# A change to a kernel

A Trainium2 kernel in Tile for eight cores. Each change is traced through the code before it is run; then its result is given, and at the end why.

## The inputs

From the reference program:

~~~python
kernel_name = 'mk_sandwich_d1_jaxref_r8_681cf9'
_drawn_inputs = setup_float32
def setup_float32(seed: int=0):
    np.random.seed(seed)
    _w = jnp.asarray
    def _L0_attn_setup():
        import jax, jax.numpy as jnp
        import numpy as np
        H = 16
        NB = 64
        NH = 6
        key = jax.random.key(0)
        k = jax.random.split(key, 6)
        E = 128
        B, S = (2, 256)
        return {'x': jax.random.normal(k[0], (B, S, E), jnp.float32), 'Wq': jax.random.normal(k[1], (E, E), jnp.float32) * E ** (-0.5), 'bq': jax.random.normal(k[2], (E,), jnp.float32) * 0.02, 'Wv': jax.random.normal(k[3], (E, E), jnp.float32) * E ** (-0.5), 'bv': jax.random.normal(k[4], (E,), jnp.float32) * 0.02, 'hyperplanes': jax.random.normal(k[5], (E // H + 1, NH), jnp.float32)}
    _L0_attn_in = _L0_attn_setup()
    def _L0_ffn_setup():
        import jax, jax.numpy as jnp
        import numpy as np
        D_IN, D_HID = (128, 512)
        def _ternary(key, shape):
            return jax.random.randint(key, shape, -1, 2).astype(jnp.float32)
        def _tlin(x, w, s):
            return jnp.einsum('bsi,oi->bso', x, w) * s
        key = jax.random.key(0)
        ks = jax.random.split(key, 12)
        inv = lambda fan: 1.0 / np.sqrt(fan).astype(np.float32)
        return {'x': jax.random.normal(ks[0], (4, 256, D_IN), dtype=jnp.float32), 'w1_w': _ternary(ks[1], (D_HID, D_IN)), 'w1_s': jax.random.uniform(ks[2], (D_HID,), dtype=jnp.float32) * inv(D_IN), 'w2_w': _ternary(ks[3], (D_HID, D_IN)), 'w2_s': jax.random.uniform(ks[4], (D_HID,), dtype=jnp.float32) * inv(D_IN), 'h1_w': _ternary(ks[5], (D_HID, D_HID)), 'h1_s': jax.random.uniform(ks[6], (D_HID,), dtype=jnp.float32) * inv(D_HID), 'h2_w': _ternary(ks[7], (D_HID, D_HID)), 'h2_s': jax.random.uniform(ks[8], (D_HID,), dtype=jnp.float32) * inv(D_HID), 'w3_w': _ternary(ks[9], (D_IN, D_HID)), 'w3_s': jax.random.uniform(ks[10], (D_IN,), dtype=jnp.float32) * inv(D_HID)}
    _L0_ffn_in = _L0_ffn_setup()
    _d = {'L0_attn_x': _L0_attn_in['x'], 'L0_attn_Wq': _L0_attn_in['Wq'], 'L0_attn_bq': _L0_attn_in['bq'], 'L0_attn_Wv': _L0_attn_in['Wv'], 'L0_attn_bv': _L0_attn_in['bv'], 'L0_attn_hyperplanes': _L0_attn_in['hyperplanes'], 'L0_ffn_w1_w': _L0_ffn_in['w1_w'], 'L0_ffn_w1_s': _L0_ffn_in['w1_s'], 'L0_ffn_w2_w': _L0_ffn_in['w2_w'], 'L0_ffn_w2_s': _L0_ffn_in['w2_s'], 'L0_ffn_h1_w': _L0_ffn_in['h1_w'], 'L0_ffn_h1_s': _L0_ffn_in['h1_s'], 'L0_ffn_h2_w': _L0_ffn_in['h2_w'], 'L0_ffn_h2_s': _L0_ffn_in['h2_s'], 'L0_ffn_w3_w': _L0_ffn_in['w3_w'], 'L0_ffn_w3_s': _L0_ffn_in['w3_s']}
    _x0 = _d['L0_attn_x']
    _d['L0_attn_x'] = jax.random.normal(jax.random.fold_in(jax.random.key(0), 1), (16, 512, 128), dtype=_x0.dtype)
    del _x0
    return _d
def setup_float32(seed=0):
    import zlib
    import numpy as np
    out = dict(_drawn_inputs(seed))
    spreads = {}
    factors = {'L0_attn_bv': 3.199}
    for name, (base, spread) in spreads.items():
        noise = np.random.default_rng([zlib.crc32(name.encode()), seed]).standard_normal(out[name].shape)
        drawn = base * np.exp(spread * noise) if base else spread * noise
        out[name] = jnp.asarray(drawn.astype(out[name].dtype))
    for name, factor in factors.items():
        out[name] = (out[name] * factor).astype(out[name].dtype)
    return out
def setup_inputs():
    return {k: jnp.asarray(v).astype(jnp.bfloat16) for k, v in setup_float32(0).items()}
~~~

## The kernel

This version passes the check below.

~~~python
import math
from concourse import mybir
import concourse.bass as bass
ALU = mybir.AluOpType
AF = mybir.ActivationFunctionType
AX = mybir.AxisListType
BF = mybir.dt.bfloat16
F32 = mybir.dt.float32
NB_ = 2
NT = 4
NH = 16
EPS = 1e-5
BETA = math.sqrt(62.0 / math.sqrt(128.0))
def input_shard_spec():
    return {"L0_attn_x": (("core_a", "core_b", "hbm"), None, None)}
def kernel(tc, ins, outs):
    nc = tc.nc
    x_in = ins["L0_attn_x"]
    out = outs[0]
    from contextlib import ExitStack
    with ExitStack() as st:
        cp = st.enter_context(tc.sbuf_pool(name="const", bufs=1))
        wp = st.enter_context(tc.sbuf_pool(name="work", bufs=2))
        pp = st.enter_context(tc.psum_pool(name="ps", bufs=1))
        dp = st.enter_context(tc.tile_pool(name="dram", bufs=1, space=bass.MemoryType.DRAM))
        def psS(dt=F32):
            return pp.tile([128, 512 if dt == F32 else 1024], dt, name="s", bufs=7)
        def psM(dt=F32):
            return pp.tile([128, 512 if dt == F32 else 1024], dt, name="m", bufs=1)
        nc.scalar.preload_act_table_set("natural_log_exp_and_others")
        x_sb = cp.tile([128, NB_, NT, 128], BF, name="x_sb")
        wqv = cp.tile([128, 2, 128], BF, name="wqv")
        nc.sync.dma_start(out=x_sb[:, 0], in_=x_in[0, :, :].rearrange("(p i) e -> p i e", i=NT))
        nc.scalar.dma_start(out=wqv[:, 0], in_=ins["L0_attn_Wq"][:, :])
        nc.sync.dma_start(out=wqv[:, 1], in_=ins["L0_attn_Wv"][:, :])
        hyp = cp.tile([9, 6], BF, name="hyp")
        bqc = cp.tile([128, 1], BF, name="bqc")
        bvB = cp.tile([128, 128], BF, name="bvB")
        nc.scalar.dma_start(out=hyp[:], in_=ins["L0_attn_hyperplanes"][:, :])
        nc.sync.dma_start(out=bqc[:], in_=ins["L0_attn_bq"][:].unsqueeze(1))
        nc.sync.dma_start(out=x_sb[:, 1], in_=x_in[1, :, :].rearrange("(p i) e -> p i e", i=NT))
        nc.sync.dma_start(out=bvB[:], in_=ins["L0_attn_bv"][:].partition_broadcast(128))
        ident = cp.tile([128, 128], BF, name="ident")
        nc.gpsimd.memset(ident[:], 0.0)
        nc.gpsimd.affine_select(out=ident[:], in_=ident[:], compare_op=ALU.not_equal, fill=1.0, base=0,
                                pattern=[[-1, 128]], channel_multiplier=1)
        id4 = ident[:].rearrange("p (r k) -> p r k", r=4)
        idg = ident[:].rearrange("p (d g r) -> p g r d", g=4, r=4)
        ones = cp.tile([128, 128], BF, name="ones")
        nc.vector.memset(ones[:], 1.0)
        x_w = cp.tile([128, 512], BF, name="x_w")
        nc.vector.memset(x_w[:], 0.0)
        cst = cp.tile([128, 8], F32, name="cst")
        for col, val in ((0, EPS), (1, math.log(BETA)), (2, 0.0), (3, -0.5)):
            nc.vector.memset(cst[:, col:col + 1], val)
        cmat = cp.tile([128, 128], BF, name="cmat")
        nc.vector.tensor_scalar(cmat[:], ident[:], -1.0 / 128.0, None, ALU.add)
        SelL = cp.tile([128, 2, 4, 4, 32], BF, name="SelL")
        SelR = cp.tile([128, 2, 4, 4, 32], BF, name="SelR")
        selm = cp.tile([16, 4, 4, 32], BF, name="selm")
        w6 = cp.tile([128, 6], BF, name="w6")
        Vp = cp.tile([128, NB_ * NT, NH, 32], BF, name="Vp")
        bm = cp.tile([128, 16], BF, name="bm")
        HB = cp.tile([128, 16, 6], BF, name="HB")
        pw = cp.tile([96, 16], BF, name="pw")
        thr = cp.tile([96, 1], F32, name="thr")
        bq = cp.tile([128, 1], F32, name="bq")
        lones = cp.tile([128, 1], F32, name="lones")
        hmask = cp.tile([128, 1], F32, name="hmask")
        selbv = cp.tile([128, 4, 4, 9], BF, name="selbv")
        wh = cp.tile([128, 256], BF, name="wh")
        wl = cp.tile([128, 128], BF, name="wl")
        rep8 = cp.tile([8, 8, 16], BF, name="rep8")
        perm = cp.tile([128, 8, 16], BF, name="perm")
        hrep = cp.tile([9, 16, 6], BF, name="hrep")
        O = cp.tile([128, NB_ * NT, 128], F32, name="O")
        x1 = cp.tile([128, NB_ * NT, 128], F32, name="x1")
        def consts_0():
            nc.vector.tensor_scalar(cmat[:], ident[:], -1.0 / 128.0, None, ALU.add)
            with nc.allow_low_precision(reason="one nonzero term"):
                nc.vector.tensor_reduce(out=bm[:], in_=ident[:].rearrange("p (d h) -> p h d", d=8), axis=AX.X, op=ALU.add)
            nc.vector.tensor_reduce(out=lones[:], in_=id4[:, :, 24:25], axis=AX.XY, op=ALU.add)
            nc.vector.tensor_reduce(out=hmask[:], in_=id4[:, :, 0:8], axis=AX.XY, op=ALU.add)
            nc.vector.tensor_scalar(hmask[:], hmask[:], 1.0 / 62.0, None, ALU.mult)
            nc.vector.tensor_copy(perm[:], ident[:].rearrange("p (h d) -> p d h", d=8))
            nc.vector.tensor_copy(rep8[:], ident[0:8, 0:8].unsqueeze(2).to_broadcast([8, 8, 16]))
            for n in range(6):
                nc.vector.memset(w6[:, n:n + 1], float(2 ** n))
            nc.gpsimd.memset(SelL[:], 0.0)
            pwt = cp.tile([96, 16, 6], BF, name="pwt")
            nc.gpsimd.tensor_tensor(pwt[:], ident[0:96, 0:96].rearrange("p (h n) -> p h n", n=6),
                                    w6[0:96].unsqueeze(1).to_broadcast([96, 16, 6]), ALU.mult)
            for c in (0, 1):
                nc.gpsimd.tensor_copy(SelL[:, 0, :, :, 8 * c:8 * c + 8], idg)
            nc.gpsimd.tensor_copy(SelL[:, 1, :, :, 16:24], idg)
            nc.gpsimd.memset(SelR[:], 0.0)
            for c in (0, 2):
                nc.gpsimd.tensor_copy(SelR[:, 0, :, :, 8 * c:8 * c + 8], idg)
            nc.gpsimd.tensor_copy(SelR[:, 1, :, :, 8:16], idg)
            nc.gpsimd.memset(selm[:], 0.0)
            nc.gpsimd.tensor_copy(selm[:, :, :, 24], ident[0:16, 0:16].rearrange("p (g r) -> p g r", g=4))
            nc.gpsimd.memset(one_row[:], 1.0)
            init_ones(0)
            init_ones(1)
            nc.gpsimd.memset(Vp[:, 0:NT], 0.0)
            nc.gpsimd.memset(Vp[:, 0:NT, :, 8:9], 1.0)
            return pwt
        def warm(n):
            ps = psM()
            for _ in range(n):
                nc.tensor.matmul(ps[:], lhsT=ones[:], rhs=x_w[:], start=True, stop=True)
        def consts_w():
            tp = psS(BF)
            for j in range(2):
                nc.tensor.transpose(tp[:, 128 * j:128 * j + 128], wqv[:, j], ident[:])
            wT = wp.tile([128, 256], BF, name="wT", bufs=1)
            nc.scalar.copy(wT[:, 0:128].rearrange("p (d h) -> p d h", d=8), tp[:, 0:128].rearrange("p (h d) -> p d h", d=8))
            nc.vector.tensor_copy(wT[:, 128:256], tp[:, 128:256])
            yield
            ps = psS()
            nc.tensor.matmul(ps[:, 0:256], lhsT=cmat[:], rhs=wT[:], start=True, stop=True)
            nc.scalar.copy(wh[:], ps[:, 0:256])
            yield
            nc.vector.tensor_tensor(wl[:], ps[:, 0:128], wh[:, 0:128], ALU.subtract)
        def consts_a():
            nc.vector.tensor_copy(hrep[:], hyp[:].unsqueeze(1).to_broadcast([9, 16, 6]))
            ps = psS()
            nc.tensor.matmul(ps[:, 0:6], lhsT=rep8[:].rearrange("p d h -> p (d h)"), rhs=hyp[0:8, :],
                             start=True, stop=True, skip_group_check=True)
            nc.tensor.matmul(ps[0:96, 6:7], lhsT=hrep[:].rearrange("p h n -> p (h n)"), rhs=ident[0:9, 8:9],
                             start=True, stop=True, skip_group_check=True)
            nc.vector.tensor_tensor(HB[:], bm[:].unsqueeze(2).to_broadcast([128, 16, 6]),
                                    ps[:, 0:6].unsqueeze(1).to_broadcast([128, 16, 6]), ALU.mult)
            nc.tensor.matmul(ps[:, 8:9], lhsT=perm[:].rearrange("p d h -> p (d h)"), rhs=bqc[:], start=True, stop=True, skip_group_check=True)
            nc.vector.tensor_scalar(bq[:], ps[:, 8:9], BETA, None, ALU.mult)
            nc.vector.tensor_scalar(thr[:], ps[0:96, 6:7], -BETA, None, ALU.mult)
        def consts_b():
            sb4 = selbv[:, :, :, 0:8]
            nc.gpsimd.tensor_tensor(sb4, bvB[:].rearrange("p (g r d) -> p g r d", g=4, r=4),
                                    id4[:, :, 8:9].unsqueeze(1).to_broadcast([128, 4, 4, 8]), ALU.mult)
            nc.gpsimd.tensor_tensor(sb4, sb4, id4[:, :, 0:8].unsqueeze(1).to_broadcast([128, 4, 4, 8]), ALU.add)
            nc.gpsimd.tensor_copy(selbv[:, :, :, 8], id4[:, :, 8].unsqueeze(1).to_broadcast([128, 4, 4]))
            nc.gpsimd.memset(Vp[:, NT:], 0.0)
            nc.gpsimd.memset(Vp[:, NT:, :, 8:9], 1.0)
        def layernorm_stats(src, nt, name, bias_col, use_pool=False):
            mv = wp.tile([128, nt, 2], F32, name=name + "mv")
            stt = wp.tile([128, nt, 6], F32, name=name + "st")
            for i in range(nt):
                nc.vector.bn_stats(stt[:, i], src(i))
            for i in range(nt):
                nc.vector.bn_aggr(mv[:, i], stt[:, i])
            rs = wp.tile([128, nt], F32, name=name + "rs")
            if use_pool:
                ve = wp.tile([128, nt], F32, name=name + "ve")
                nc.gpsimd.tensor_scalar(ve[:], mv[:, :, 1], EPS, None, ALU.add)
                nc.gpsimd.tensor_tensor(rs[:], ve[:], cst[:, 3:4].to_broadcast([128, nt]), ALU.pow)
            else:
                ln = wp.tile([128, nt], F32, name=name + "ln")
                nc.scalar.activation(ln[:], mv[:, :, 1], AF.Ln, bias=cst[:, 0:1])
                nc.scalar.activation(rs[:], ln[:], AF.Exp, bias=cst[:, bias_col:bias_col + 1], scale=-0.5)
            return mv, rs
        st_b = [dict(L=[None] * 4, R=[None] * 4, H=[None] * 4) for _ in range(NB_)]
        bk_dram = [dp.tile([16, 512], BF, name="bkd%d" % b) for b in range(NB_)]
        Lt = [cp.tile([128, 4, 512], BF, name="Lt%d" % b) for b in range(NB_)]
        Rt = [cp.tile([128, 4, 512], BF, name="Rt%d" % b) for b in range(NB_)]
        Ht = [cp.tile([128, 4, 512], BF, name="Ht%d" % b) for b in range(NB_)]
        one_row = cp.tile([16, 512], BF, name="one_row")
        dL = [dp.tile([32, 16, 512], BF, name="dL%d" % b) for b in range(NB_)]
        dR = [dp.tile([32, 16, 512], BF, name="dR%d" % b) for b in range(NB_)]
        dH = [dp.tile([32, 16, 512], BF, name="dH%d" % b) for b in range(NB_)]
        def evac_L(b, g, ps):
            nc.scalar.activation(Lt[b][:, g], ps[:], AF.Identity, bias=lones[:])
            nc.gpsimd.tensor_scalar(Ht[b][:, g], Lt[b][:, g], hmask[:], None, ALU.mult)
        def st_rows(dst, lo, src):
            nc.sync.dma_start(out=dst[lo:lo + 8].rearrange("d h f -> (d h) f"), in_=src[:])
        def ld_rows(t, n, src, g0):
            for r in range(4):
                nc.sync.dma_start(out=t[32 * r:32 * r + n, g0:4], in_=src[:].rearrange("k (g r) f -> r k g f", r=4)[r, :, g0:4])
        def init_ones(b):
            nc.sync.dma_start(out=dL[b][24], in_=one_row[:])
            for t, lo in ((dL[b], 25), (dR[b], 25), (dH[b], 8)):
                nc.sync.dma_start(out=t[lo:32].rearrange("k h f -> h k f"), in_=x_w[0:16, :].unsqueeze(1).to_broadcast([16, 32 - lo, 512]))
        def mm_R(b, g, ps):
            S = st_b[b]
            nc.tensor.matmul(ps[:], lhsT=SelR[:, 0, g].rearrange("p r k -> p (r k)"), rhs=S["HI"][:], start=True, stop=False)
            nc.tensor.matmul(ps[:], lhsT=SelR[:, 1, g].rearrange("p r k -> p (r k)"), rhs=S["LO"][:], start=False, stop=False)
        def end_R(b, g, ps):
            nc.tensor.matmul(ps[:], lhsT=selm[:, g].rearrange("p r k -> p (r k)"), rhs=st_b[b]["mrow"][:], start=False, stop=True)
            nc.scalar.copy(Rt[b][:, g], ps[:])
        def prep(b):
            S = st_b[b]
            first = b == 0
            tp = psS(BF)
            for i in range(NT):
                nc.tensor.transpose(tp[:, 128 * i:128 * i + 128], x_sb[:, b, i], ident[:])
            xT = wp.tile([128, 512], BF, name="xT")
            nc.scalar.copy(xT[:], tp[:, 0:512])
            mv, rs = layernorm_stats(lambda i: x_sb[:, b, i], NT, "l1", 1)
            yield
            dg = wp.tile([128, 2, NT, 128], BF, name="dg", bufs=1)
            rsh = wp.tile([128, NT], BF, name="rsh")
            rsl = wp.tile([128, NT], F32, name="rsl")
            nc.vector.tensor_copy(rsh[:], rs[:])
            for i in range(NT):
                nc.vector.tensor_scalar(dg[:, 0, i], ident[:], rs[:, i:i + 1], None, ALU.mult)
            nc.vector.tensor_tensor(rsl[:], rs[:], rsh[:], ALU.subtract)
            for i in range(NT):
                nc.vector.tensor_scalar(dg[:, 1, i], ident[:], rsl[:, i:i + 1], None, ALU.mult)
            yield
            pr = psS()
            nc.tensor.matmul(pr[:], lhsT=wh[:, 0:128], rhs=xT[:], start=True, stop=False)
            nc.tensor.matmul(pr[:], lhsT=wl[:], rhs=xT[:], start=False, stop=True)
            rb_ps = psS()
            for k in range(2):
                nc.tensor.matmul(rb_ps[:], lhsT=ones[:], rhs=dg[:, k].rearrange("p t e -> p (t e)"), start=(k == 0), stop=(k == 1))
            prs = wp.tile([128, 512], F32, name="prs", bufs=1)
            nc.scalar.copy(prs[:], pr[:])
            yield
            Pf = wp.tile([128, 512], F32, name="Pf", bufs=1)
            nc.vector.tensor_tensor(Pf[:], prs[:], rb_ps[:], ALU.mult)
            HI = cp.tile([128, 512], BF, name="HI%d" % b)
            LO = cp.tile([128, 512], BF, name="LO%d" % b)
            S["HI"], S["LO"] = HI, LO
            nc.scalar.activation(HI[:], Pf[:], AF.Identity, bias=bq[:])
            yield
            nc.vector.scalar_tensor_tensor(LO[:], Pf[:], bq[:], HI[:], ALU.add, ALU.subtract)
            bp = psS()
            nc.tensor.matmul(bp[0:96, :], lhsT=HB[:].rearrange("p h n -> p (h n)"), rhs=HI[:], start=True, stop=False)
            if first:
                Lps = psS()
                nc.tensor.matmul(Lps[:], lhsT=SelL[:, 0, 0].rearrange("p r k -> p (r k)"), rhs=HI[:], start=True, stop=False)
            nc.tensor.matmul(bp[0:96, :], lhsT=HB[:].rearrange("p h n -> p (h n)"), rhs=LO[:], start=False, stop=True)
            if first:
                nc.tensor.matmul(Lps[:], lhsT=SelL[:, 1, 0].rearrange("p r k -> p (r k)"), rhs=LO[:], start=False, stop=True)
            pm = wp.tile([128, 2], F32, name="pm")
            nc.vector.tensor_reduce(out=pm[:, 0:1], in_=HI[:], axis=AX.X, op=ALU.max)
            g0 = 1 if first else 0
            st_rows(dL[b], 0, HI)
            st_rows(dL[b], 8, HI)
            st_rows(dL[b], 16, LO)
            ld_rows(Lt[b], 32, dL[b], g0)
            hd = wp.tile([128, 512], BF, name="hd", bufs=1)
            nc.gpsimd.tensor_scalar(hd[:], HI[:], 1.0 / 62.0, 1.0, ALU.mult, ALU.mult)
            st_rows(dH[b], 0, hd)
            ld_rows(Ht[b], 32, dH[b], g0)
            if first:
                evac_L(b, 0, Lps)
            sq = wp.tile([128, 512], BF, name="sq", bufs=1)
            nc.gpsimd.tensor_tensor(sq[:], HI[:], HI[:], ALU.mult)
            yield
            bits = wp.tile([96, 512], BF, name="bits")
            nc.vector.tensor_scalar(bits[:], bp[0:96, :], thr[:], None, ALU.is_ge)
            nc.vector.tensor_reduce(out=pm[:, 1:2], in_=HI[:], axis=AX.X, op=ALU.min)
            Bb = cp.tile([128, NH, 512], BF, name="big", bufs=2)
            S["Bb"] = Bb
            def bcast(hs):
                for h in hs:
                    ps = psS()
                    nc.tensor.matmul(ps[:], lhsT=pw[:, h:h + 1].to_broadcast([96, 128]), rhs=bits[:], start=True, stop=True)
                    nc.scalar.copy(Bb[:, h], ps[:])
            if first:
                bcast((0, 1))
            bt_ps = psS()
            for i in range(NT):
                nc.tensor.matmul(bt_ps[:, 16 * i:16 * i + 16], lhsT=bits[:, 128 * i:128 * i + 128], rhs=pw[:], start=(i == 0), stop=(i == 3), skip_group_check=True)
            bt = cp.tile([128, NT, 16], F32, name="bt%d" % b)
            nc.vector.tensor_copy(bt[:], bt_ps[:, 0:64].rearrange("p (t h) -> p t h", h=16))
            S["bt"] = bt
            yield
            c1 = wp.tile([128, 512], BF, name="c1", bufs=1)
            c2 = wp.tile([128, 512], BF, name="c2", bufs=1)
            nc.vector.tensor_scalar(c1[:], HI[:], pm[:, 0:1], None, ALU.mult)
            nc.vector.tensor_scalar(c2[:], HI[:], pm[:, 1:2], None, ALU.mult)
            nc.vector.tensor_tensor(c1[:], c1[:], c2[:], ALU.max)
            bk = psS()
            nc.tensor.matmul(bk[0:16, :], lhsT=pw[:], rhs=bits[:], start=True, stop=True)
            bkr = wp.tile([16, 512], BF, name="bkr")
            nc.scalar.copy(bkr[:], bk[0:16, :])
            nc.sync.dma_start(out=bk_dram[b][:], in_=bkr[:])
            for g in range(1 if first else 0, 4):
                nc.sync.dma_start(out=Bb[:, 4 * g:4 * g + 4], in_=bk_dram[b][4 * g:4 * g + 4, :].partition_broadcast(128))
            if first:
                bcast((2, 3))
            st_rows(dR[b], 0, HI)
            st_rows(dR[b], 8, LO)
            st_rows(dR[b], 16, HI)
            yield
            es = psS()
            ct = psS(BF)
            for i in range(NT):
                nc.tensor.transpose(ct[:, 128 * i:128 * i + 128], c1[:, 128 * i:128 * i + 128], ident[:])
            for i in range(NT):
                nc.tensor.matmul(es[:, 16 * i:16 * i + 16], lhsT=sq[:, 128 * i:128 * i + 128], rhs=bm[:], start=(i == 0), stop=(i == 3), skip_group_check=True)
            em = wp.tile([128, NT * 16], F32, name="em")
            em3 = em[:].rearrange("p (t h) -> p t h", t=4)
            nc.vector.tensor_reduce(out=em3, in_=ct[:, 0:512].rearrange("p (t d h) -> p t h d", t=4, d=8), axis=AX.X, op=ALU.max)
            nc.vector.tensor_tensor(em[:], em[:], es[:, 0:64], ALU.max)
            mn = wp.tile([128, NT, 16], BF, name="mn")
            nc.vector.tensor_scalar(mn[:].rearrange("p t h -> p (t h)"), em[:], -63.0 / 62.0, -5.0, ALU.mult, ALU.add)
            yield
            if first:
                Rps = psS()
                mm_R(b, 0, Rps)
            set_mrow(b, mn)
            if first:
                end_R(b, 0, Rps)
            nc.sync.dma_start(out=dR[b][24], in_=S["mrow"][:])
            ld_rows(Rt[b], 32, dR[b], g0)
            yield
            vps = psS()
            for i in range(NT):
                nc.tensor.matmul(vps[:, 128 * i:128 * i + 128], lhsT=xT[:, 128 * i:128 * i + 128], rhs=wh[:, 128:256], start=(i == 0), stop=(i == 3), skip_group_check=True)
            rsv = wp.tile([128, NT], F32, name="rsv")
            nc.vector.tensor_scalar(rsv[:], rs[:], 1.0 / BETA, None, ALU.mult)
            nc.vector.tensor_tensor(Vp[:, NT * b:NT * b + NT, :, 0:8], rsv[:].unsqueeze(2).unsqueeze(3).to_broadcast([128, NT, 16, 8]),
                                    vps[:].rearrange("p (t h d) -> p t h d", t=4, d=8), ALU.mult)
            yield
        def set_mrow(b, mn):
            mp = psS()
            for i in range(NT):
                nc.tensor.matmul(mp[0:16, 128 * i:128 * i + 128], lhsT=mn[:, i], rhs=ident[:], start=(i == 0), stop=(i == 3), skip_group_check=True)
            mrow = wp.tile([16, 512], BF, name="mrow")
            nc.scalar.copy(mrow[:], mp[0:16, :])
            st_b[b]["mrow"] = mrow
        OFF = (0, 512, 896, 1152)
        SYM = {(g, half): False for g in range(4) for half in range(2)}
        scur = {}
        mcur = {}
        Ecur = {}
        units = [(b, g, half, i) for b in range(NB_) for g in range(4) for i in range(NT) for half in range(2)]
        def do_s(u):
            if u >= len(units):
                return
            b, g, half, i = units[u]
            S = st_b[b]
            L = Lt[b][:, g]
            sym = SYM[g, half]
            c0 = 128 * i if sym else 0
            w = 512 - c0
            if sym and i == 0:
                for j in range(2):
                    mcur[b, g, half, j] = wp.tile([128, 1280], BF, name="M", bufs=6)
            sp = []
            for j in range(2):
                r = 2 * half + j
                rr = slice(32 * r, 32 * r + 32)
                ps = psS()
                nc.tensor.matmul(ps[:, 0:w], lhsT=L[rr, 128 * i:128 * i + 128], rhs=Ht[b][rr, g, c0:512], start=True, stop=True)
                sp.append(ps)
            for j in range(2):
                h = 4 * g + 2 * half + j
                dst = mcur[b, g, half, j][:, OFF[i]:OFF[i] + w] if sym else sp[j][:]
                nc.vector.scalar_tensor_tensor(dst, S["Bb"][:, h, c0:512], S["bt"][:, i, h:h + 1], sp[j][:, 0:w], ALU.is_equal, ALU.mult)
            scur[u] = sp
        def do_a(u):
            b, g, half, i = units[u]
            S = st_b[b]
            L, R = Lt[b][:, g], Rt[b][:, g]
            sym = SYM[g, half]
            A = [psS() for _ in range(2)] if sym else scur[u]
            for j in range(2):
                r = 2 * half + j
                rr = slice(32 * r, 32 * r + 32)
                nc.tensor.matmul(A[j][:], lhsT=L[rr, 128 * i:128 * i + 128], rhs=R[rr, :], start=sym, stop=not sym, skip_group_check=True)
            if sym:
                for j in range(2):
                    M = mcur[b, g, half, j]
                    for k in range(i):
                        o = OFF[k] + 128 * (i - k)
                        nc.tensor.matmul(A[j][:, 128 * k:128 * k + 128], lhsT=M[:, o:o + 128], rhs=ident[:], start=False, stop=False, skip_group_check=True)
                    nc.tensor.matmul(A[j][:, 128 * i:512], lhsT=ident[:], rhs=M[:, OFF[i]:OFF[i] + 512 - 128 * i], start=False, stop=True, skip_group_check=True)
            for j in range(2):
                E = wp.tile([128, 512], BF, name="E", bufs=24)
                nc.scalar.activation(E[:], A[j][:], AF.Exp)
                Ecur[b, g, i, 2 * half + j] = E
        otc = {}
        def av_part(b, g, i):
            if i == 0:
                otc[b, g] = psM()
            OT = otc[b, g]
            for r in range(4):
                nc.tensor.matmul(OT[32 * r:32 * r + 32, :], lhsT=Vp[:, NT * b + i, 4 * g + r, :], rhs=Ecur[b, g, i, r][:],
                                 start=(i == 0), stop=(i == NT - 1), skip_group_check=True)
        def av_end(b, g):
            OTs = wp.tile([128, 512], BF, name="OTs")
            nc.scalar.copy(OTs[:], otc[b, g][:])
            yield
            ot = psM()
            otv = ot[:].rearrange("p (t r k) -> p t r k", t=4, r=4)
            for i in range(NT):
                nc.tensor.matmul(otv[:, i, :, 0:9], lhsT=OTs[:, 128 * i:128 * i + 128], rhs=selbv[:, g], start=(i == 0), stop=(i == 3), skip_group_check=True)
            rec = wp.tile([128, NT, 4], F32, name="rec")
            nc.vector.reciprocal(rec[:], otv[:, :, :, 8])
            nc.vector.tensor_tensor(O[:, NT * b:NT * b + NT, 32 * g:32 * g + 32].rearrange("p t (r d) -> p t r d", d=8),
                                    otv[:, :, :, 0:8], rec[:].unsqueeze(3).to_broadcast([128, NT, 4, 8]), ALU.mult)
            yield
        xn2T = cp.tile([128, NB_, 512], BF, name="xn2T")
        def post_attn(b):
            bg = b == 0
            eng = nc.gpsimd if bg else nc.vector
            sl = slice(NT * b, NT * b + NT)
            def stats(src, name):
                stt = wp.tile([128, NT, 6], F32, name=name + "st")
                mv = wp.tile([128, NT, 2], F32, name=name + "mv")
                for i in range(NT):
                    nc.vector.bn_stats(stt[:, i], src[:, NT * b + i])
                    if i % 2 == 1:
                        yield
                for i in range(NT):
                    nc.vector.bn_aggr(mv[:, i], stt[:, i])
                yield
                ln = wp.tile([128, NT], F32, name=name + "ln")
                rs = wp.tile([128, NT], F32, name=name + "rs")
                nc.scalar.activation(ln[:], mv[:, :, 1], AF.Ln, bias=cst[:, 0:1])
                nc.scalar.activation(rs[:], ln[:], AF.Exp, bias=cst[:, 2:3], scale=-0.5)
                yield
                res[name] = (mv, rs)
            res = {}
            yield from stats(O, "l2")
            mv, rs = res["l2"]
            t = wp.tile([128, NT, 128], F32, name="lt")
            for i in range(NT):
                eng.tensor_scalar(t[:, i], O[:, NT * b + i], mv[:, i, 0:1], rs[:, i:i + 1], ALU.subtract, ALU.mult)
            eng.tensor_tensor(x1[:, sl], t[:], x_sb[:, b], ALU.add)
            for _ in range(4 if bg else 0):
                yield
            yield from stats(x1, "l3")
            mv, rs = res["l3"]
            xn = wp.tile([128, NT, 128], BF, name="xn2")
            for i in range(NT):
                eng.tensor_scalar(xn[:, i], x1[:, NT * b + i], mv[:, i, 0:1], rs[:, i:i + 1], ALU.subtract, ALU.mult)
            for _ in range(4 if bg else 0):
                yield
            tp = psS(BF)
            for i in range(NT):
                nc.tensor.transpose(tp[:, 128 * i:128 * i + 128], xn[:, i], ident[:])
            nc.scalar.copy(xn2T[:, b], tp[:, 0:512])
            yield
        w1T = cp.tile([128, 4, 128], BF, name="w1T")
        w2T = cp.tile([128, 4, 128], BF, name="w2T")
        h1T = cp.tile([128, 4, 512], BF, name="h1T")
        h2T = cp.tile([128, 4, 512], BF, name="h2T")
        w3T = cp.tile([128, 4, 128], BF, name="w3T")
        def prep_weights():
            nc.gpsimd.tensor_scalar(w3n[:], w3n[:], sc[:, 16:17], 1.0, ALU.mult, ALU.mult)
            tp = psS(BF)
            for m in range(4):
                nc.tensor.transpose(tp[:, 128 * m:128 * m + 128], w1n[:, m], ident[:])
                nc.tensor.transpose(tp[:, 512 + 128 * m:640 + 128 * m], w2n[:, m], ident[:])
            nc.scalar.copy(w1T[:].rearrange("p m o -> p (m o)"), tp[:, 0:512])
            nc.scalar.copy(w2T[:].rearrange("p m o -> p (m o)"), tp[:, 512:1024])
            yield
            for (src, dst) in ((h1n, h1T), (h2n, h2T)):
                for k2 in range(2):
                    tp = psS(BF)
                    for kk in range(2):
                        k = 2 * k2 + kk
                        for m in range(4):
                            nc.tensor.transpose(tp[:, 512 * kk + 128 * m:512 * kk + 128 * m + 128], src[:, m, 128 * k:128 * k + 128], ident[:])
                    nc.scalar.copy(dst[:, 2 * k2:2 * k2 + 2].rearrange("p k o -> p (k o)"), tp[:])
                    yield
            tp = psS(BF)
            for k in range(4):
                nc.tensor.transpose(tp[:, 128 * k:128 * k + 128], w3n[:, 128 * k:128 * k + 128], ident[:])
            nc.scalar.copy(w3T[:].rearrange("p k o -> p (k o)"), tp[:, 0:512])
        gT = cp.tile([128, 4, NB_, 512], BF, name="ff", bufs=2)
        h1o = cp.tile([128, 4, NB_, 512], BF, name="ff", bufs=2)
        h2o = cp.tile([128, 4, NB_, 512], BF, name="ff", bufs=2)
        yo = cp.tile([128, NB_ * NT, 128], BF, name="yo")
        def ffn_a(b):
            for m in range(4):
                ps = [psS()[:], psS()[:]]
                nc.tensor.matmul(ps[0], lhsT=w1T[:, m], rhs=xn2T[:, b], start=True, stop=True)
                nc.tensor.matmul(ps[1], lhsT=w2T[:, m], rhs=xn2T[:, b], start=True, stop=True)
                s = wp.tile([128, 512], BF, name="silu", bufs=3)
                nc.scalar.activation(s[:], ps[0], AF.Silu, scale=sc[:, m:m + 1])
                nc.vector.scalar_tensor_tensor(gT[:, m, b], ps[1], sc[:, 4 + m:5 + m], s[:], ALU.mult, ALU.mult)
        def ffn_h(src, wT, dst, sbase, b):
            for m2 in range(2):
                for mm in range(2):
                    ps = psS()
                    m = 2 * m2 + mm
                    for k in range(4):
                        nc.tensor.matmul(ps[:], lhsT=wT[:, k, 128 * m:128 * m + 128], rhs=src[:, k, b], start=(k == 0), stop=(k == 3))
                    nc.scalar.activation(dst[:, m, b], ps[:], AF.Gelu, scale=sc[:, sbase + m:sbase + m + 1])
        def ffn_out(b):
            ps = psS()
            for i in range(NT):
                for k in range(4):
                    nc.tensor.matmul(ps[:, 128 * i:128 * i + 128], lhsT=h2o[:, k, b, 128 * i:128 * i + 128], rhs=w3T[:, k],
                                     start=(i == 0 and k == 0), stop=(i == 3 and k == 3), skip_group_check=True)
            mv, rs = layernorm_stats(lambda i: ps[:, 128 * i:128 * i + 128], NT, "l4", 2, use_pool=True)
            t = wp.tile([128, NT, 128], F32, name="lt4")
            for i in range(NT):
                nc.vector.tensor_scalar(t[:, i], ps[:, 128 * i:128 * i + 128], mv[:, i, 0:1], rs[:, i:i + 1], ALU.subtract, ALU.mult)
            nc.vector.tensor_tensor(yo[:, NT * b:NT * b + NT], t[:], x1[:, NT * b:NT * b + NT], ALU.add)
        def drain(gen):
            for _ in gen:
                pass
        sc_b = cp.tile([128, 17], BF, name="sc_b")
        sc = cp.tile([128, 17], F32, name="sc")
        w1n = cp.tile([128, 4, 128], BF, name="w1n")
        w2n = cp.tile([128, 4, 128], BF, name="w2n")
        h1n = cp.tile([128, 4, 512], BF, name="h1n")
        h2n = cp.tile([128, 4, 512], BF, name="h2n")
        w3n = cp.tile([128, 512], BF, name="w3n")
        def load_weights():
            nc.sync.dma_start(out=w1n[:], in_=ins["L0_ffn_w1_w"][:, :].rearrange("(m p) i -> p m i", p=128))
            nc.sync.dma_start(out=w2n[:], in_=ins["L0_ffn_w2_w"][:, :].rearrange("(m p) i -> p m i", p=128))
            nc.sync.dma_start(out=h1n[:], in_=ins["L0_ffn_h1_w"][:, :].rearrange("(m p) i -> p m i", p=128))
            nc.sync.dma_start(out=h2n[:], in_=ins["L0_ffn_h2_w"][:, :].rearrange("(m p) i -> p m i", p=128))
            nc.sync.dma_start(out=w3n[:], in_=ins["L0_ffn_w3_w"][:, :])
            for k, n in enumerate(("w1_s", "w2_s", "h1_s", "h2_s")):
                nc.sync.dma_start(out=sc_b[:, 4 * k:4 * k + 4], in_=ins["L0_ffn_" + n][:].rearrange("(m p) -> p m", p=128))
            nc.sync.dma_start(out=sc_b[:, 16:17], in_=ins["L0_ffn_w3_s"][:].unsqueeze(1))
            nc.gpsimd.tensor_copy(sc[:], sc_b[:])
        ET = mybir.EngineType
        LA, AVLAG, WARM0, WARM1, WARM2 = 2, 2, 5, 2, 3
        with tc.manual_schedule(engines={ET.PE, ET.DVE, ET.Activation, ET.Pool, ET.SP}):
            pwt = consts_0()
            cw = consts_w()
            p0 = prep(0)
            p1 = prep(1)
            warm(WARM0)
            next(cw)
            next(p0)
            with nc.allow_low_precision(reason="one nonzero term"):
                nc.vector.tensor_reduce(out=pw[:], in_=pwt[:], axis=AX.X, op=ALU.add)
            next(cw)
            drain(cw)
            next(p0)
            consts_a()
            next(p0)
            next(p1)
            next(p0)
            warm(WARM1)
            next(p0)
            next(p1)
            next(p1)
            next(p0)
            next(p1)
            next(p0)
            next(p1)
            consts_b()
            next(p0)
            next(p1)
            warm(WARM2)
            do_s(0)
            next(p0)
            next(p0)
            next(p1)
            do_s(1)
            fifo = []
            def gsteps(fn, *args):
                fn(*args)
                yield
            fifo.insert(0, p1)
            fifo.append(gsteps(load_weights))
            avf, pst = [], []
            def misc():
                while fifo:
                    try:
                        next(fifo[0])
                        return
                    except StopIteration:
                        fifo.pop(0)
            avq = []
            for u in range(len(units)):
                do_s(u + LA)
                do_a(u)
                b, g, half, i = units[u]
                if avq and avq[0][0] <= u:
                    _, ab, ag, ai = avq.pop(0)
                    av_part(ab, ag, ai)
                    if ai == 3:
                        avf.append(av_end(ab, ag))
                        if ag == 3:
                            pst.append(post_attn(ab))
                if avf:
                    if next(avf[0], 1):
                        avf.pop(0)
                elif pst:
                    if next(pst[0], 1):
                        pst.pop(0)
                else:
                    misc()
                if half == 1:
                    avq.append((u + AVLAG, b, g, i))
                if u == 40:
                    fifo.append(prep_weights())
            for _, ab, ag, ai in avq:
                av_part(ab, ag, ai)
            drain(av_end(1, 3))
            for q in avf + pst:
                drain(q)
            drain(post_attn(1))
            while fifo:
                misc()
        for b in range(NB_):
            ffn_a(b)
        for b in range(NB_):
            ffn_h(gT, h1T, h1o, 8, b)
        for b in range(NB_):
            ffn_h(h1o, h2T, h2o, 12, b)
            ffn_out(b)
        every = cp.tile([128, 8, NB_ * NT * 128], BF, name="big", bufs=2)
        with tc.collective(replica_groups=[list(range(8))], shared_outs=[every[:]], sems=1) as cc:
            (recv,) = cc.sems
            inc = cc.remote_dma_broadcast_einops(every[:], yo[:].rearrange("p t e -> p (t e)"), remote_sem=recv, repeat="R p f -> S p R f")
            cc.wait_inc(recv, 16, acquire=[every[:]])
        ov = out[:, :, :].rearrange("(r b) (p i) e -> p r b i e", b=NB_, i=NT)
        ev = every[:].rearrange("p r (b i e) -> p r b i e", b=NB_, i=NT)
        for r in range(8):
            eng = nc.sync if r % 2 == 0 else nc.scalar
            eng.dma_start(out=ov[:, r].rearrange("p b i e -> p b (i e)"), in_=ev[:, r].rearrange("p b i e -> p b (i e)"))
~~~

## The check

Each version is built for the chip and then run in the instruction-level simulator with its race detector on. The run must end, and the outputs must be finite and agree with the reference within bounds. A version can fail by a data race, a semaphore race, a deadlock, NaN or inf, wrong values, a read of memory that it has not written, or a refusal by the build. The simulator fills memory that was never written with NaN and refuses most reads of bytes that still belong to an earlier tile. Tile gives a tile its slot at its first write; tiles of one tag take their slots in the order in which the code first writes them, while other ready work may be reordered; a deadlock over slots is found when the kernel is built.

## Change 1, to the kernel above

~~~diff
--- before.py
+++ after.py
@@ -66,6 +66,7 @@
         thr = cp.tile([96, 1], F32, name="thr")
         bq = cp.tile([128, 1], F32, name="bq")
         lones = cp.tile([128, 1], F32, name="lones")
+        mk8 = cp.tile([8, 4], BF, name="mk8")
         hmask = cp.tile([128, 1], F32, name="hmask")
         selbv = cp.tile([128, 4, 4, 9], BF, name="selbv")
         wh = cp.tile([128, 256], BF, name="wh")
@@ -82,6 +83,7 @@
             nc.vector.tensor_reduce(out=lones[:], in_=id4[:, :, 24:25], axis=AX.XY, op=ALU.add)
             nc.vector.tensor_reduce(out=hmask[:], in_=id4[:, :, 0:8], axis=AX.XY, op=ALU.add)
             nc.vector.tensor_scalar(hmask[:], hmask[:], 1.0 / 62.0, None, ALU.mult)
+            nc.vector.tensor_tensor(mk8[:], ident[0:8, 0:4], ident[0:8, 4:8], ALU.add)
             nc.vector.tensor_copy(perm[:], ident[:].rearrange("p (h d) -> p d h", d=8))
             nc.vector.tensor_copy(rep8[:], ident[0:8, 0:8].unsqueeze(2).to_broadcast([8, 8, 16]))
             for n in range(6):
@@ -197,22 +199,20 @@
             nc.scalar.copy(xT[:], tp[:, 0:512])
             mv, rs = layernorm_stats(lambda i: x_sb[:, b, i], NT, "l1", 1)
             yield
-            dg = wp.tile([128, 2, NT, 128], BF, name="dg", bufs=1)
-            rsh = wp.tile([128, NT], BF, name="rsh")
-            rsl = wp.tile([128, NT], F32, name="rsl")
-            nc.vector.tensor_copy(rsh[:], rs[:])
-            for i in range(NT):
-                nc.vector.tensor_scalar(dg[:, 0, i], ident[:], rs[:, i:i + 1], None, ALU.mult)
-            nc.vector.tensor_tensor(rsl[:], rs[:], rsh[:], ALU.subtract)
-            for i in range(NT):
-                nc.vector.tensor_scalar(dg[:, 1, i], ident[:], rsl[:, i:i + 1], None, ALU.mult)
+            rs8 = wp.tile([128, 8], BF, name="rs8")
+            nc.vector.tensor_copy(rs8[:, 0:4], rs[:])
+            nc.vector.tensor_tensor(rs8[:, 4:8], rs[:], rs8[:, 0:4], ALU.subtract)
+            rt = psS(BF)
+            nc.tensor.transpose(rt[0:8, 0:128], rs8[:], ident[:])
+            zr = wp.tile([8, NT, 128], BF, name="zr")
+            nc.vector.tensor_tensor(zr[:], mk8[:].unsqueeze(2).to_broadcast([8, NT, 128]),
+                                    rt[0:8, 0:128].unsqueeze(1).to_broadcast([8, NT, 128]), ALU.mult)
             yield
             pr = psS()
             nc.tensor.matmul(pr[:], lhsT=wh[:, 0:128], rhs=xT[:], start=True, stop=False)
             nc.tensor.matmul(pr[:], lhsT=wl[:], rhs=xT[:], start=False, stop=True)
             rb_ps = psS()
-            for k in range(2):
-                nc.tensor.matmul(rb_ps[:], lhsT=ones[:], rhs=dg[:, k].rearrange("p t e -> p (t e)"), start=(k == 0), stop=(k == 1))
+            nc.tensor.matmul(rb_ps[:], lhsT=ones[0:8, :], rhs=zr[:].rearrange("p t e -> p (t e)"), start=True, stop=True)
             prs = wp.tile([128, 512], F32, name="prs", bufs=1)
             nc.scalar.copy(prs[:], pr[:])
             yield
@@ -311,9 +311,9 @@
             for i in range(NT):
                 nc.tensor.matmul(vps[:, 128 * i:128 * i + 128], lhsT=xT[:, 128 * i:128 * i + 128], rhs=wh[:, 128:256], start=(i == 0), stop=(i == 3), skip_group_check=True)
             rsv = wp.tile([128, NT], F32, name="rsv")
-            nc.vector.tensor_scalar(rsv[:], rs[:], 1.0 / BETA, None, ALU.mult)
-            nc.vector.tensor_tensor(Vp[:, NT * b:NT * b + NT, :, 0:8], rsv[:].unsqueeze(2).unsqueeze(3).to_broadcast([128, NT, 16, 8]),
-                                    vps[:].rearrange("p (t h d) -> p t h d", t=4, d=8), ALU.mult)
+            nc.gpsimd.tensor_scalar(rsv[:], rs[:], 1.0 / BETA, 1.0, ALU.mult, ALU.mult)
+            for i in range(NT):
+                nc.scalar.activation(Vp[:, NT * b + i, :, 0:8], vps[:, 128 * i:128 * i + 128].rearrange("p (h d) -> p h d", d=8), AF.Copy, scale=rsv[:, i:i + 1])
             yield
         def set_mrow(b, mn):
             mp = psS()
@@ -389,10 +389,18 @@
             otv = ot[:].rearrange("p (t r k) -> p t r k", t=4, r=4)
             for i in range(NT):
                 nc.tensor.matmul(otv[:, i, :, 0:9], lhsT=OTs[:, 128 * i:128 * i + 128], rhs=selbv[:, g], start=(i == 0), stop=(i == 3), skip_group_check=True)
+            Og = O[:, NT * b:NT * b + NT, 32 * g:32 * g + 32].rearrange("p t (r d) -> p t r d", d=8)
             rec = wp.tile([128, NT, 4], F32, name="rec")
-            nc.vector.reciprocal(rec[:], otv[:, :, :, 8])
-            nc.vector.tensor_tensor(O[:, NT * b:NT * b + NT, 32 * g:32 * g + 32].rearrange("p t (r d) -> p t r d", d=8),
-                                    otv[:, :, :, 0:8], rec[:].unsqueeze(3).to_broadcast([128, NT, 4, 8]), ALU.mult)
+            if b == 1 and g == 3:
+                nc.vector.reciprocal(rec[:], otv[:, :, :, 8])
+                nc.vector.tensor_tensor(Og, otv[:, :, :, 0:8], rec[:].unsqueeze(3).to_broadcast([128, NT, 4, 8]), ALU.mult)
+            else:
+                ots = wp.tile([128, NT, 4, 8], F32, name="ots")
+                lden = wp.tile([128, NT, 4], F32, name="lden")
+                nc.scalar.activation(lden[:], otv[:, :, :, 8], AF.Ln)
+                nc.scalar.activation(rec[:], lden[:], AF.Exp, scale=-1.0)
+                nc.scalar.copy(ots[:], otv[:, :, :, 0:8])
+                nc.gpsimd.tensor_tensor(Og, ots[:], rec[:].unsqueeze(3).to_broadcast([128, NT, 4, 8]), ALU.mult)
             yield
         xn2T = cp.tile([128, NB_, 512], BF, name="xn2T")
         def post_attn(b):
@@ -544,17 +552,18 @@
             consts_b()
             next(p0)
             next(p1)
-            warm(WARM2)
             do_s(0)
             next(p0)
-            next(p0)
             next(p1)
             do_s(1)
+            next(p1)
+            next(p0)
+            next(p1)
+            next(p1)
             fifo = []
             def gsteps(fn, *args):
                 fn(*args)
                 yield
-            fifo.insert(0, p1)
             fifo.append(gsteps(load_weights))
             avf, pst = [], []
             def misc():
@@ -596,20 +605,21 @@
             drain(post_attn(1))
             while fifo:
                 misc()
+        ov = out[:, :, :].rearrange("(r b) (p i) e -> p r b i e", b=NB_, i=NT)
+        def gather(b):
+            every = cp.tile([128, NH, 512], BF, name="big", bufs=2)
+            ev = every[:, 0:8]
+            with tc.collective(replica_groups=[list(range(8))], shared_outs=[ev], sems=1) as cc:
+                (recv,) = cc.sems
+                cc.remote_dma_broadcast_einops(ev, yo[:, NT * b:NT * b + NT].rearrange("p t e -> p (t e)"), remote_sem=recv, repeat="R p f -> S p R f")
+                cc.wait_inc(recv, 16, acquire=[ev])
+            for k in range(4):
+                eng = nc.sync if k % 2 == 0 else nc.scalar
+                eng.dma_start(out=ov[:, 2 * k:2 * k + 2, b].rearrange("p r i e -> p r (i e)"), in_=every[:, 2 * k:2 * k + 2])
         for b in range(NB_):
             ffn_a(b)
         for b in range(NB_):
             ffn_h(gT, h1T, h1o, 8, b)
-        for b in range(NB_):
             ffn_h(h1o, h2T, h2o, 12, b)
             ffn_out(b)
-        every = cp.tile([128, 8, NB_ * NT * 128], BF, name="big", bufs=2)
-        with tc.collective(replica_groups=[list(range(8))], shared_outs=[every[:]], sems=1) as cc:
-            (recv,) = cc.sems
-            inc = cc.remote_dma_broadcast_einops(every[:], yo[:].rearrange("p t e -> p (t e)"), remote_sem=recv, repeat="R p f -> S p R f")
-            cc.wait_inc(recv, 16, acquire=[every[:]])
-        ov = out[:, :, :].rearrange("(r b) (p i) e -> p r b i e", b=NB_, i=NT)
-        ev = every[:].rearrange("p r (b i e) -> p r b i e", b=NB_, i=NT)
-        for r in range(8):
-            eng = nc.sync if r % 2 == 0 else nc.scalar
-            eng.dma_start(out=ov[:, r].rearrange("p b i e -> p b (i e)"), in_=ev[:, r].rearrange("p b i e -> p b (i e)"))
+            gather(b)
~~~

### Trace

1. Hunks in order.
 - `mk8` `[8, 4]` BF is added in `const`. A DVE add in `consts_0` writes it.
 - `prep` segment 2: `dg`, `rsh` and `rsl` go. `rs8` `[128, 8]`, PSUM `rt` (tag `s`) and `zr` `[8, 4, 128]` come, and `rb_ps` becomes one K=8 matmul.
 - `prep` last segment: `rsv` moves to Pool, and the `Vp` writes move to four ScalarE `AF.Copy` calls with a per-partition scale.
 - `av_end`: except for b=1, g=3, the reciprocal becomes Ln and Exp on ScalarE, with a copy to `ots` and a Pool multiply into `O`.
 - Driver: `warm(WARM2)` is removed, the `p0`/`p1` calls are reordered, and `p1` leaves `fifo`.
 - Tail: one gather becomes `gather(b)` per batch, with tag `big`. The second `for b in range(NB_):` before the h2 layer is removed, so h1, h2, output and gather run per batch. Besides `big`, tags touched include `ff` (bufs=2) and `s` (bufs=7).

2. `mk8` and `zr` values. `mk8[k, t] = ident[k, t] + ident[k, t+4]`, which is 1 when k = t or k = t+4. The transpose gives `rt[k, p] = rs8[p, k]`: rows 0–3 hold the high parts and rows 4–7 the low parts. `zr[k, t, p]` keeps rows t and t+4. With `lhsT=ones[0:8, :]` the sum over k is hi + lo for (t, p), laid out t-major as `dg` was. The DVE multiply has one PSUM input (`rt`) and one SBUF input (`mk8`), and the Trainium skill's PSUM page allows one. The output is SBUF. `ident` is written before `consts_0`. The values hold.

3. `Vp` on ScalarE. `vps[:, 128*i : 128*i+128]` viewed as `[128, 16, 8]` matches `Vp[:, NT*b+i, :, 0:8]`. `rsv` is `[128, 4]` F32 written by Pool from SBUF `rs`, so Pool does not touch PSUM. The page on ScalarE gives scale as a `[128,1]` pointer operand. Column 8 keeps its 1.0 from the memsets in `consts_0` and `consts_b`, both earlier. No fault is found here.

4. `av_end`. `otv[..., 8]` is a sum of exponentials, hence positive, so Ln is finite unless every term underflows, which would also have broken the old reciprocal. exp(-ln x) = 1/x. Pool reads `ots` and `rec`, both SBUF, and writes `O`, also SBUF. The PSUM readers are now ScalarE only. For b=1, g=3 the old path stays. No wrong number shows.

5. Driver order. `prep` has ten segments. Before the changed block, `p0` has run 1–8 and `p1` 1–6. After it: `do_s(0)`, p0 s9, p1 s7, `do_s(1)`, p1 s8, p0 s10, p1 s9, p1 s10. All ten are reached on both.
 Does tag `s` overflow its 7 slots? `do_s(0)` and `do_s(1)` hold 4 tiles until `do_a(0)` and `do_a(1)`. On top, p1 s8 holds `es` and `ct` (6 in total), s10 holds `vps` (5), and s9 holds `mp` (5). In the loop, `do_s(2)` makes 6, then `do_a(0)` frees 2. It fits. `rt` is read in its own segment. `Vp` for b=0 is written before the first `av_part`. This closes.

6. Tag `big`. First writes in order are `Bb` of b=0, `Bb` of b=1, `every` of gather 0, `every` of gather 1. Both `Bb` tiles finish inside the unit loop, so each `every` gets a slot. Shape `[128, 16, 512]` equals that of `Bb`. `ev` has 8×512 elements, which the broadcast of `yo[:, 4b:4b+4]` (512 per core) fills. The stores read `every[:, 2k:2k+2]` for k = 0..3, rows 0–7 only, so nothing unwritten is read. `ov[:, 2k:2k+2, b]` indexes match. How `wait_inc(recv, 16)` counts is internal to the builder; the constant is unchanged.

7. Tag `ff`. `gT`, `h1o` and `h2o` are three tiles named "ff" with `bufs=2`. First writes: `gT` in `ffn_a(0)`, `h1o` in `ffn_h(gT, h1T, h1o, 8, 0)`, `h2o` in `ffn_h(h1o, h2T, h2o, 12, 0)`. Each tile spans both batches. `h2o` needs the slot of `gT`, which is free only after every access of `gT`.
 Before: both trips of `ffn_h(gT, ...)` came ahead of the first h2 write, so all `gT` readers preceded it.
 After: trip b=0 writes `h2o[:, 0, 0]` while `ffn_h(gT, h1T, h1o, 8, 1)`, a reader of `gT[:, k, 1]`, is in trip b=1, later in the code.

8. Can reordering save it? The section lies outside `manual_schedule`, so the b=1 h1 matmuls could be pulled ahead if nothing else holds them. Those matmuls are the first writes of `psS()` tiles of tag `s`. In code order tag `s` goes: four tiles of h1 b=0; four of h2 b=0; one of `ffn_out(0)`; then four of h1 b=1.
 The four h2 b=0 tiles can be written, since `h1o` for b=0 exists. They fit in 7 slots once the h1 tiles are evacuated, but their Gelu evacuations into `h2o` wait for the slot. The next tile is `ps` of `ffn_out(0)`, whose first write is the matmul with `lhsT=h2o[:, k, b, 128 * i:128 * i + 128]`. It needs `h2o`.
 Tiles of one tag are first written in code order, so h1 b=1 may not take its `s` tile before `ffn_out(0)` takes its own.

9. The cycle: `h2o`'s first write waits for the release of `gT`; that release waits for the h1 b=1 matmuls; these wait in tag `s` behind `ffn_out(0)`'s `ps`; that first write waits for `h2o`. All four edges come from printed lines and do not depend on timing. Free `s` slots (three remain) do not help, since order in the tag is what blocks.

10. Could an earlier refusal outrank it? SBUF: `dg` (2 KiB) goes; `zr` (2 × 1 KiB), `ots` (2 × 512 B) and a few small tiles come, so growth is about 1 KiB. `every` falls to the size of `Bb`. Operands in steps 2 to 4 are legal as far as stated.

11. Weighing. The arithmetic, PSUM counts and gather indices close. The fused per-batch FFN loop over three `ff` tiles in two slots makes a cycle that exists on every schedule. The forecast is a slot deadlock found at build, with little left for a builder rule that escapes it.

Verdict before the run: it deadlocks (chance of passing: 5 in 100).

### Result

The version deadlocked.

~~~text
concourse.bass_interp.DeadlockException: Deadlock detected!
Tile ff_178 (needed by I-1793, InstActivation from kernel.py::493) is waiting for a slot of tag 'ff' (without tag= or offset=, a tile's tag is its name) of pool 'const' (bufs=2); all of that tag's slots are held by ff_176, ff_177.
If the tiles on a line above must be live at the same time, raise bufs= for their tag or give some of them another tag.
Core 0, ins I-1813, InstMatmult from kernel.py::498 deadlocked waiting for instruction I-1793, InstActivation from kernel.py::493 to complete in instruction I-1813
Core 0, ins I-1814, InstMatmult from kernel.py::498 deadlocked waiting for instruction I-1799, InstActivation from kernel.py::493 to complete in instruction I-1814
Core 0, ins I-1814, InstMatmult from kernel.py::498 deadlocked waiting for instruction I-1813, InstMatmult from kernel.py::498 to start in instruction I-1814
Core 0, ins I-1815, InstMatmult from kernel.py::498 deadlocked waiting for instruction I-1814, InstMatmult from kernel.py::498 to start in instruction I-1815
Core 0, ins I-1818, InstMatmult from kernel.py::498 deadlocked waiting for instruction I-1799, Ins
~~~

## Trying a fix

Steps 7 to 9 found this: `ff_178` is `h2o`, `ff_176` and `ff_177` are `gT` and `h1o`; I-1793 is the waiting Gelu write, I-1813 the `ffn_out(0)` matmul. Restoring the deleted loop line puts every `gT` reader before `h2o`'s first write, without extra SBUF.

~~~diff
--- before.py
+++ after.py
@@ -621,4 +621,5 @@
         for b in range(NB_):
             ffn_h(gT, h1T, h1o, 8, b)
+        for b in range(NB_):
             ffn_h(h1o, h2T, h2o, 12, b)
             ffn_out(b)
~~~

Both h1 batches now read `gT` before `h2o` takes its slot, and their `s` tiles precede that of `ffn_out(0)`, so the cycle is gone. The h2 layer, output and `gather(b)` stay per batch. No space is added. The remaining risk is a hidden fault: two collectives over part of a `big` tile, the ScalarE reciprocal's accuracy, or the new `Vp` writes. The traced steps make these unlikely. Chance of passing: 86 in 100.

The patched version stopped with an error in the simulator.

~~~text
concourse.bass_interp.WorkerFailure: Worker process crashed during simulation: 1 (exit code 1)
Worker 1 raised AssertionError: Valid range for Ln on the Scalar Engine is [-1.8446744073709552e19, 1.8446744073709552e19], got 4.7979243e24
~~~

### A second try, on top of the first

The run shows that the slot deadlock is gone and that another fault, hidden by it, now shows. `Ln` on ScalarE accepts magnitudes up to 1.8446744073709552e19, and worker 1 passed 4.7979243e24. The other `Ln` calls take variances of normalised data, so the likely source is the change's `lden` line in `av_end`. Its input `otv[:, :, :, 8]` sums exponentials. The shift `mn` comes from `em`, the larger of the self product and a maximum over single dimensions. A whole query-key product can exceed it, so an exponent near 57 is possible. Step 4 asked only for a positive sum. The repair tried here is to supply a reciprocal without that range. The VectorE `reciprocal` did so in the passing kernel; `ots` and the Pool multiply stay.

~~~diff
--- before.py
+++ after.py
@@ -397,7 +397,5 @@
             else:
                 ots = wp.tile([128, NT, 4, 8], F32, name="ots")
-                lden = wp.tile([128, NT, 4], F32, name="lden")
-                nc.scalar.activation(lden[:], otv[:, :, :, 8], AF.Ln)
-                nc.scalar.activation(rec[:], lden[:], AF.Exp, scale=-1.0)
+                nc.vector.reciprocal(rec[:], otv[:, :, :, 8])
                 nc.scalar.copy(ots[:], otv[:, :, :, 0:8])
                 nc.gpsimd.tensor_tensor(Og, ots[:], rec[:].unsqueeze(3).to_broadcast([128, NT, 4, 8]), ALU.mult)
~~~

`rec` is again computed as in the passing kernel, for any finite nonzero denominator. VectorE and ScalarE both read the `m` tile `ot`, and Tile orders them and holds the slot until both finish. Pool multiplies from `ots` and `rec` in SBUF. Dropping `lden` lowers space use. What remains is a fault not yet reached in the tail, above all in the two gathers over part of a `big` tile. Chance of passing: 88 in 100.

The patched version passed the check.

The run confirms that both faults are cured for the check; nothing was run on a chip. Given up are the h1 layer's place in the per-batch loop and the reciprocal's move off VectorE. `bufs=3` on `ff` was another place, untried.

"variances of normalised data" is false: the other `Ln` calls take variances of `x_sb`, `O` and `x1`, which are not yet normalised; the FFN output goes through `use_pool=True` and meets no `Ln`. "asked only for a positive sum" is false: step 4 also named underflow.

## Why change 1 failed

The deciding rules are the check's: a tile takes its slot at first write, and the tiles of one tag are first written in code order. Before the change, separate loops protected the three `ff` tiles, since every h1 read of `gT` preceded the first `h2o` write.

The second fault rests on the range that the simulator's message prints: the input of `Ln` on ScalarE must stay within about 1.8e19 in magnitude. A sum of exponentials can be finite, positive and far above that. Before the change the VectorE reciprocal took this sum directly, and no `Ln` saw it.

On a chip. The build stops while the instructions are being ordered, so no program exists and nothing reaches a chip.

On a chip. The build stops while the instructions are being ordered, so no program exists and nothing reaches a chip.

The trace in hindsight. Steps 7 to 9 decided the deadlock. The tag `s` edge is supported by the stated order rule, not printed in the message.

Step 4 closed too early. It looked at the sign of the sum and at underflow, but not at the upper end of the range of `Ln`, so "No wrong number shows" did not clear the new path. Step 11's "The arithmetic, PSUM counts and gather indices close" repeats that gap.

Step 10 is false where it says "`every` falls to the size of `Bb`". The old `[128, 8, 1024]` and the new `[128, 16, 512]` both hold 8192 elements per partition, so the size does not change; the growth of about 1 KiB stands without it.

Step 6 left the counting behind `wait_inc` to the builder. The patched version keeps the rewritten gather and the reordered `prep` calls unchanged, so it settles that doubt for the check.

To carry over. When stage loops over batches are fused, list the tiles sharing a tag and check that every reader of the tile whose slot is reused comes before the new tile's first write; if a reader comes later, check whether another tag's first-write order, or a value it needs, keeps it from moving ahead. When a reciprocal becomes Ln and Exp, bound its input at both ends: a positive, finite value can still lie outside the range of `Ln`.
